# A change to a kernel

A Trainium2 kernel in raw Bass. Each change is traced through the code before it is run; then its result is given, and at the end why.

## The inputs

From the reference program:

~~~python
kernel_name = 'mk_prb_d1_jaxref_r8_7c9216'
~~~

The reference program's inputs, by name, type and shape:

~~~text
L0_attn_x: float32 [1, 2048, 256]
L0_attn_Wqkv: float32 [768, 256]
L0_attn_Wout: float32 [256, 256]
L0_ffn_gate_w: float32 [32, 256]
L0_ffn_w11: float32 [32, 128, 256]
L0_ffn_w33: float32 [32, 128, 256]
L0_ffn_w22: float32 [32, 256, 128]
L0_ffn_sw1: float32 [256, 256]
L0_ffn_sw2: float32 [256, 256]
L0_ffn_sw3: float32 [256, 256]
~~~

## The kernel

This version passes the check below. Parts that the changes do not touch are left out, as marked.

~~~python
from contextlib import ExitStack
import numpy as np
import concourse.bass as bass
from concourse import mybir
ALU = mybir.AluOpType
ACT = mybir.ActivationFunctionType
AX = mybir.AxisListType
F32 = mybir.dt.float32
BF16 = mybir.dt.bfloat16
I32 = mybir.dt.int32
U32 = mybir.dt.uint32
F16 = mybir.dt.float16
P = 128
T = 2048
NT = T // P
D = 256
DC = D // P
H = 16
DH = D // H
HG = 4
NG = H // HG
GW = HG * DH
E = 32
INTER = 128
G = 8
EG = E // G
TOPK_G = 4
TOPK = 6
ROUTE_SCALE = 2.5
EPS = 1e-5
SLOT_TILES = T * TOPK // P + E
SLOTS = SLOT_TILES * P
ATTN_SCALE = DH ** -0.5
TERMS = 6
KQ = TERMS * DH
KM = KQ + 3
CH = 512
NCH = T // CH
TPC = CH // P
QT4 = NT // 4
NB = 4
FT = 4
XR = 8
HOT = 4
XW = D + E
AHEAD = 4
TOKENS_FROM, TOKENS_TO = 4, 21
EXPERTS_AT = (1, NCH - 1)
PROJECT_FROM = 146
VW = 32
MASKED = -1e30
SATURATED = 16.6355
GONE = -1e30
SENTINEL = 1e38
PICKED = 2e38
C_QK, C_V, C_G, C_U, C_L = 0, 2 * D, 3 * D, 4 * D, 5 * D
C_END = C_L + E
EARLY, LATE = slice(0, QT4), slice(QT4, NT)
HALF = NT // 2
def strips(g, c):
    return [("mx", g, c, t, j, p) for t in range(TPC * c, TPC * c + TPC) for j in range(HG // 2) for p in range(c + 1)]
def turns(g, c):
    return [(kind, g, j, c) for kind in ("q", "k") for j in range(HG // 2)]
def projections(tiles):
    order = [("oT", tiles[0])]
    for t in tiles:
        if t + 1 in tiles:
            order.append(("oT", t + 1))
        order.append(("oM", t))
    return order
def due(goals, at):
    upto = 0
    for (a0, n0), (a1, n1) in zip(goals, goals[1:]):
        if at > a0:
            upto = n0 + -(-(n1 - n0) * (min(at, a1) - a0) // (a1 - a0))
    return upto
def whole_order():
    key_blocks = [(g, c, kb) for g in range(NG) for c in range(NCH) for kb in range(TPC * (c + 1))]
    scores, score_goals = [], [(0, 0)]
    for c in range(1, NCH):
        scores += strips(0, c)
        score_goals.append((4 * (key_blocks.index((0, c, 0)) - 1), len(scores)))
    score_goals[-1] = (4 * (key_blocks.index((0, NCH - 1, 0)) - 1), len(scores))
    for g in range(1, NG):
        for c in range(NCH):
            scores += turns(g, c)
            scores += strips(g, c)
            if c == 1 and g + 1 < NG:
                scores.append(("prep", g + 1, 0))
        if g + 1 < NG:
            scores.append(("prep", g + 1, 1))
        score_goals.append((4 * (key_blocks.index((g, NCH - 1, 0)) - 1), len(scores)))
    tokens = [("tok", t) for t in range(NT)] + [("tokens",)]
    token_goals = [(0, 0), (4 * TOKENS_FROM, 0), (4 * TOKENS_TO, len(tokens))]
    ready = NT - TPC
    ends = projections(range(ready))
    end_goals = [(0, 0), (4 * PROJECT_FROM, 0), (4 * (len(key_blocks) - 1), len(ends))]
    order = [step for c in range(NCH) for step in turns(0, c)]
    opening = len(order)
    order += strips(0, 0) + [("mc", 0, 0), ("mt", 0, 0)]
    fills = [[scores, score_goals, 0], [tokens, token_goals, 0], [ends, end_goals, 0]]
    later = []
    at = 0
    def some(everything=False):
        nonlocal at
        at += 1
        for fill in fills:
            steps, goals, done = fill
            upto = len(steps) if everything else max(done, due(goals, at))
            for step in steps[done:upto]:
                order.append(step)
                if step[0] == "mx" and step == strips(step[1], step[2])[-1]:
                    order.append(("mc", *step[1:3]))
                    later.append((at + 2, ("mt", *step[1:3])))
            fill[2] = upto
        for when, step in [x for x in later if x[0] <= at]:
            order.append(step)
            later.remove((when, step))
    def values(pending):
        order.append(("pv", *pending))
        if pending[2] == TPC * (pending[1] + 1) - 1:
            order.append(("oe", *pending[:2]))
            later.append((at + 4, ("ot", *pending[:2])))
            if pending[1] == NCH - 1:
                order.append(("v4", pending[0] + 1))
    pending = None
    for g, c, kb in key_blocks:
        if (g, c, kb) == (*EXPERTS_AT, 0):
            values(pending)
            order.append(later.pop()[1])
            pending = None
            before = len(order)
        order.append(("st", g, c, kb, 0))
        some()
        order.append(("st", g, c, kb, 1))
        some()
        if pending:
            values(pending)
        order.append(("st", g, c, kb, 2))
        some()
        order.append(("st", g, c, kb, 3))
        some()
        pending = (g, c, kb)
    some(True)
    assert not later
    order += [("pv", *pending), ("oe", *pending[:2]), ("ot", *pending[:2])]
    return order[:opening], order[opening:before], order[before:] + projections(range(ready, NT))
def places(order, belongs):
    return {step: n for n, step in enumerate(step for step in order if belongs(step))}
def for_scalar(step):
    return step[0] in ("st", "q") or step[0] == "k" and step[1] == 0
def for_vector(step):
    return step[0] in ("mx", "mt", "ot", "oT", "oM") or step[0] == "k" and step[1] > 0
def parity(group):
    return group % 2
def layer(nc, x, wqkvT, sw1T, sw3T, gateT, sw2T, woutT, wexp, cos, sin, out):
    xn_dram = nc.dram_tensor("normed_rows", [T, XW], F32, kind="Internal").ap()
    yg_dram = nc.dram_tensor("expert_rows", [SLOTS, D], F32, kind="Internal").ap()
    opening, early, late = whole_order()
    order = opening + early + late
    A_AT, D_AT = places(order, for_scalar), places(order, for_vector)
    PV_AT = places(order, lambda step: step[0] == "pv")
    OE_AT = places(order, lambda step: step[0] == "oe")
    MC_AT = places(order, lambda step: step[0] == "mc")
    with ExitStack() as ctx:
        def sb(name, shape, dt=F32):
            return ctx.enter_context(nc.sbuf_tensor(name, shape, dt))
        def sem(name):
            return ctx.enter_context(nc.semaphore(name))
        d_ring = [ctx.enter_context(nc.psum_tensor(f"vector_banks{i}", [P, 2, 512], F32)) for i in range(2)]
        bank = [d_ring[0][:, 0, :], d_ring[0][:, 1, :], d_ring[1][:, 0, :], d_ring[1][:, 1, :]]
        bank += [ctx.enter_context(nc.psum_tensor(f"bank{i}", [P, 512], F32)) for i in range(4, 8)]
        a_ring = bank[4:6]
        pv_bank, gu_bank = bank[6], bank[7]
        def carve(region, words):
            at = 0
            def take(shape, dt=F32):
                nonlocal at
                n = int(np.prod(shape[1:])) * (2 if dt in (BF16, F16) else 4) // 4
                part = region[0:shape[0], at:at + n]
                at += n
                assert at <= words
                if dt != F32:
                    part = part.bitcast(dt)
                if len(shape) == 3:
                    part = part.rearrange("p (a b) -> p a b", b=shape[2])
                elif len(shape) == 4:
                    part = part.rearrange("p (a b c) -> p a b c", b=shape[2], c=shape[3])
                return part
            return take
        turned = sb("turned", [P, 2 * HG * T])
        probs = sb("probs", [P, 4 * 2 * CH])
        QW = HG * T // 2
        before = carve(turned[:, 0:2 * QW], 2 * QW)
        routing = carve(turned[:, 2 * QW:], 2 * QW)
        ffn = carve(turned[:, 3 * QW:], QW)
        before_probs = carve(probs, 4 * 2 * CH)
        ffn_probs = carve(probs, 4 * 2 * CH)
        res = sb("res", [P, NT, D])
        xn_all = sb("xn_all", [P, NT, D])
        qk_all = sb("qk_all", [P, NT, 2 * D])
        v_all = sb("v_all", [P, NT, D])
        o_all = v_all
        ident = sb("ident", [P, P])
        identb = sb("identb", [P, P], BF16)
        wcat = before_probs([P, DC, C_END])
        wout = sb("wout", [P, DC, D])
        sw2 = before_probs([P, DC, D])
        cos_sb = before([P, NT, 2 * DH])
        sin_sb = before([P, NT, 2 * DH])
        stat = before([P, NT, 6])
        mv = before([P, NT, 2])
        var = before([P, NT])
        root = before([P, NT])
        rstd = before([P, NT])
        newton = before([P, NT])
        xT = [before([P, DC, P]) for b in range(2)]
        rope_c = before([P, 2 * D])
        rope_s = before([P, 2 * D])
        th = [before([P, D]) for b in range(2)]
        g1 = [before([P, D]) for b in range(2)]
        u1 = [before([P, D]) for b in range(2)]
        hm = [before([P, D]) for b in range(2)]
        hb = [before([P, D]) for b in range(2)]
        hT = [before([P, DC, P]) for b in range(2)]
        logit = routing([P, NT, E])
        sig = routing([P, NT, E])
        key = routing([P, NT, E])
        gx = routing([P, NT, G + TOPK_G])
        ex = routing([P, NT, E + 8 - TOPK])
        top = routing([P, NT, 8])
        pick = routing([P, NT, E])
        pickb = routing([P, NT, E], BF16)
        lo_hot = [routing([P, TOPK, P], F16) for b in range(HOT)]
        hi_hot = [routing([P, TOPK, P], F16) for b in range(HOT)]
        row_i = routing([P, P], I32)
        count_from_0 = routing([P, P], F16)
        count_from_1 = routing([P, P], F16)
        token_i = routing([P, NT], I32)
        token = routing([P, NT])
        hi_i = routing([P, NT, TOPK], U32)
        hi = routing([P, NT, TOPK])
        lo1 = routing([P, NT, TOPK])
        wgt = routing([P, NT, E])
        wsum = sb("wsum", [P, NT])
        triu = sb("triu", [P, P], BF16)
        onesb = sb("onesb", [P, P], BF16)
        ones_e = routing([P, E])
        cnt = routing([P, E], I32)
        pad = routing([P, E])
        ends = sb("ends", [P, E])
        tile_at = sb("tile_at", [P, 1])
        tile_i = sb("tile_i", [P, 1], I32)
        owner = sb("owner", [P, 1])
        owner_cmp = routing([P, E])
        owner_row = sb("owner_row", [1, P], I32)
        ends_row = sb("ends_row", [1, E], I32)
        slot = sb("slot", [P, NT, 8])
        slot_i = sb("slot_i", [P, NT, TOPK], U32)
        tok_i = sb("tok_i", [P, SLOT_TILES], U32)
        slot_w = sb("slot_w", [P, SLOT_TILES])
        cat = [sb("cat_q", [P, NT, HG, KQ], BF16), sb("cat_k", [P, NT, HG, KM], BF16)]
        rem = sb("rem", [P, HALF, HG, DH])
        QK = turned[:, :].bitcast(BF16)
        def q_turned(rows, j, q0, w):
            return QK[rows, j * T + q0:j * T + q0 + w]
        def k_turned(par, rows, j, k0, w):
            at = (1 + par) * HG * T + j * T + k0
            return QK[rows, at:at + w]
        def two_heads(at, rows, j, c):
            return QK[rows, at + 2 * j * T:at + 2 * (j + 1) * T].rearrange("p (h q) -> p h q", q=T)[:, :, c * CH:(c + 1) * CH]
        V4 = sb("V4", [P, NT, HG, VW])
        PT = [probs[:, i * 2 * CH:(i + 1) * 2 * CH].rearrange("p (h q) -> p h q", q=CH) for i in range(4)]
        mask_q = sb("mask_q", [P, P], BF16)
        mask_k = sb("mask_k", [P, P], BF16)
        mpart = sb("mpart", [P, TPC, HG, NCH])
        mneg = sb("mneg", [P, TPC * HG])
        mrem = sb("mrem", [P, TPC * HG])
        mcat = sb("mcat", [P, TPC * HG, 3], BF16)
        oT = sb("oT", [P, CH])
        rden = sb("rden", [P, TPC, HG])
        wt = xn_all[:, 0:NB * 3, :].rearrange("p (b a) d -> p b (a d)", b=NB)
        wt_flat = xn_all[:, 0:NB * 3, :].rearrange("p a d -> p (a d)")
        xg = ffn([P, XR, XW])
        otT = [ffn([P, DC, P]) for b in range(2)]
        xgT = [ffn_probs([P, DC, P]) for b in range(2)]
        eth = [ffn_probs([P, INTER]) for b in range(2)]
        em = [ffn_probs([P, INTER]) for b in range(2)]
        eh = [ffn_probs([P, INTER]) for b in range(2)]
        ehT = [ffn_probs([P, P]) for b in range(2)]
        ysb = [ffn_probs([P, FT, D]) for b in range(2)]
        names = """x_in w_in tables_in w2_in xn_stored ident_made counts_made
            var_ready root_ready xn_ready qk_ready xT_psum xT_ready proj_done rope_done proj_read act_ready hT_psum hT_ready
            shared_done shared_added
            sig_exp pick_ready ranks_done owner_ready owner_psum owner_row_ready plan_ready slots_ready
            routed weights_stored hot_made hot_used tok_ready slot_w_made
            parts_ready vector_bank_full vector_bank_read scalar_bank_full scalar_bank_read
            v4_ready mcat_ready pv_done o_read
            exp_x_psum exp_x_ready gu_done gate_ready exp_h_ready exp_hT_psum exp_hT_ready y_done y_read weights_in written""".split()
        s = {n: sem(n) for n in names}
        rows_in = [sem(f"rows_in{b}") for b in range(XR)]
        y_stored = [sem(f"y_stored{b}") for b in range(2)]
        combined = [sem(f"combined{b}") for b in range(AHEAD)]
        block = ctx.enter_context(nc.Block())
        @block.sync
        def _(sp):
            def load_x(tiles):
                sp.dma_start(res[:, tiles, :], x[tiles.start * P:tiles.stop * P, :].rearrange("(t p) d -> p t d", p=P)
                             ).then_inc(s["x_in"], 16)
            load_x(EARLY)
            for dst, src, width in ((C_QK, wqkvT, 3 * D), (C_G, sw1T, D), (C_U, sw3T, D), (C_L, gateT, E)):
                sp.dma_start(wcat[:, :, dst:dst + width],
                             src.rearrange("(c p) n -> p c n", p=P)).then_inc(s["w_in"], 16)
            sp.dma_start(cos_sb[:, :, :], cos.rearrange("(t p) n -> p t n", p=P)).then_inc(s["tables_in"], 16)
            sp.dma_start(sin_sb[:, :, :], sin.rearrange("(t p) n -> p t n", p=P)).then_inc(s["tables_in"], 16)
            sp.wait_ge(s["x_in"], 16)
            load_x(LATE)
            sp.dma_start(sw2[:, :, :], sw2T.rearrange("(c p) n -> p c n", p=P)).then_inc(s["w2_in"], 16)
            sp.dma_start(wout[:, :, :], woutT.rearrange("(c p) n -> p c n", p=P)).then_inc(s["w2_in"], 16)
            for quarter in range(4):
                sp.wait_ge(s["xn_ready"], QT4 * (quarter + 1))
                rows = xn_dram[quarter * QT4 * P:(quarter + 1) * QT4 * P, :].rearrange("(t p) d -> p t d", p=P)
                sp.dma_start(rows[:, :, 0:D], xn_all[:, quarter * QT4:(quarter + 1) * QT4, :]).then_inc(s["xn_stored"], 16)
                sp.wait_ge(s["routed"], quarter + 1)
                sp.dma_start(rows[:, :, D:XW], wgt[:, quarter * QT4:(quarter + 1) * QT4, :]).then_inc(s["weights_stored"], 16)
            def load(e, b, first=False):
                if not first:
                    end = sp.value_load(ends_row[0:1, bass.ds(e - NB, 1)], min_val=1, max_val=SLOT_TILES + 1)
                if not first or b:
                    sp.wait_ge(s["weights_in"], 16 * e)
                if not first:
                    sp.wait_ge(s["y_done"], end)
                    e = sp.snap(e, min_val=0, max_val=E - 1)
                sp.dma_start(wt[:, b, :], wexp[bass.ds(e, 1), :, :].rearrange("e p n -> (e p) n")).then_inc(s["weights_in"], 16)
            sp.wait_ge(s["plan_ready"], 1)
            sp.wait_ge(s["xn_stored"], 16 * 4)
            for b in range(NB):
                load(b, b, True)
            with sp.Fori(1, E // NB) as i:
                for b in range(NB):
                    load(NB * i + b, b)
            for t in range(NT):
                sp.wait_ge(s["vector_bank_read"], D_AT["oM", t] + 1)
                sp.dma_start(out[t * P:(t + 1) * P, :], res[:, t, :]).then_inc(s["written"], 16)
            sp.wait_ge(s["written"], 16 * NT)
        @block.gpsimd
        def _(gp):
            gp.memset(V4[:, :, :, :], 0.0)
            gp.memset(ident[:, :], 0.0)
            gp.memset(identb[:, :], 0.0)
            gp.memset(mask_q[:, :], 0.0)
            gp.memset(mask_k[:, :], 0.0)
            gp.memset(triu[:, :], 1.0)
            gp.memset(onesb[:, :], 1.0)
            gp.memset(ones_e[:, :], 1.0)
            gp.memset(cat[1][:, :, :, KQ:KM], 1.0)
            gp.memset(gx[:, :, G:], SENTINEL)
            gp.memset(ex[:, :, E:], SENTINEL)
            gp.iota(tile_i[:, :], [[0, 1]], base=0, channel_multiplier=P)
            gp.iota(row_i[:, :], [[1, P]], base=0, channel_multiplier=0)
            gp.iota(token_i[:, :], [[P, NT]], base=0, channel_multiplier=1)
            gp.drain()
            gp.tensor_copy(count_from_0[:, :], row_i[:, :])
            gp.tensor_copy(token[:, :], token_i[:, :])
            gp.drain()
            gp.tensor_scalar(count_from_1[:, :], count_from_0[:, :], 1.0, None, ALU.add)
            gp.drain()
            gp.memset(V4[:, :, :, DH:DH + 1], 1.0)
            for m in (ident, identb):
                gp.affine_select(out=m[:, :], in_=m[:, :], compare_op=ALU.not_equal, fill=1.0, base=0,
                                 pattern=[[-1, P]], channel_multiplier=1)
            gp.affine_select(out=mask_q[:, :], in_=mask_q[:, :], compare_op=ALU.is_ge, fill=MASKED, base=0,
                             pattern=[[-1, P]], channel_multiplier=1)
            gp.affine_select(out=mask_k[:, :], in_=mask_k[:, :], compare_op=ALU.is_ge, fill=MASKED, base=0,
                             pattern=[[1, P]], channel_multiplier=-1)
            gp.affine_select(out=triu[:, :], in_=triu[:, :], compare_op=ALU.is_gt, fill=0.0, base=0,
                             pattern=[[1, P]], channel_multiplier=-1)
            gp.tensor_copy(tile_at[:, :], tile_i[:, :]).then_inc(s["ident_made"], 1)
            places = (((0, 1, 4), (2, 3), 5), ((0, 2, 5), (1, 3), 4))
            def prepare(g, tiles, signal=True):
                left = rem[:, 0:tiles.stop - tiles.start, :, :]
                for c, (his, mids, lo) in zip(range(2), places):
                    src = qk_all[:, tiles, bass.ds(g * GW + c * D, GW)].rearrange("p t (h d) -> p t h d", d=DH)
                    def part(n):
                        return cat[c][:, tiles, :, n * DH:(n + 1) * DH]
                    for n in his:
                        gp.tensor_copy(part(n), src)
                    gp.drain()
                    gp.tensor_tensor(left, src, part(his[0]), ALU.subtract)
                    gp.drain()
                    for n in mids:
                        gp.tensor_copy(part(n), left)
                    gp.drain()
                    last = gp.tensor_tensor(part(lo), left, part(mids[0]), ALU.subtract)
                    gp.drain()
                if signal:
                    last.then_inc(s["parts_ready"], 1)
            for quarter in range(4):
                gp.wait_ge(s["qk_ready"], QT4 * (quarter + 1))
                prepare(0, slice(QT4 * quarter, QT4 * (quarter + 1)), quarter % 2 == 1)
            def prepare_next(g, half):
                for ring, full in ((A_AT, "scalar_bank_full"), (D_AT, "vector_bank_full")):
                    read = [ring[step] for c in (2 * half, 2 * half + 1) for step in turns(g - 1, c) if step in ring]
                    if read:
                        gp.wait_ge(s[full], max(read) + 1)
                prepare(g, slice(HALF * half, HALF * (half + 1)))
            prepare_next(1, 0)
            gp.wait_ge(s["slots_ready"], 1)
            for t in range(NT):
                if t >= HOT:
                    gp.wait_ge(s["hot_used"], t - HOT + 1)
                for j in range(TOPK):
                    gp.tensor_scalar(lo_hot[t % HOT][:, j, :], count_from_1[:, :], lo1[:, t, j:j + 1], None, ALU.is_equal)
                    last = gp.tensor_scalar(hi_hot[t % HOT][:, j, :], count_from_0[:, :], hi[:, t, j:j + 1],
                                            token[:, t:t + 1], ALU.is_equal, ALU.mult)
                last.then_inc(s["hot_made"], 1)
            prepare_next(1, 1)
            prepare_next(2, 0)
            prepare_next(2, 1)
            gp.wait_ge(s["xn_stored"], 16 * 4)
            gp.wait_ge(s["weights_stored"], 16 * 4)
            gp.wait_ge(s["tok_ready"], 1)
            gp.wait_ge(s["plan_ready"], 1)
            def take_weights(n):
                e = gp.value_load(owner_row[0:1, n:n + 1], min_val=0, max_val=E - 1)
                gp.wait_ge(rows_in[n % XR], 16 * (n // XR + 1))
                gp.tensor_copy(slot_w[:, n:n + 1], xg[:, n % XR, bass.ds(D + e, 1)]).then_inc(s["slot_w_made"], 1)
            for n in range(SLOT_TILES):
                if n >= XR:
                    gp.wait_ge(s["exp_x_psum"], n - XR + 1)
                    gp.wait_ge(s["slot_w_made"], n - XR + 1)
                gp.indirect_dma_start(xg[:, n % XR, :], None, xn_dram,
                                      bass.IndirectOffsetOnAxis(ap=tok_i[:, n:n + 1], axis=0)).then_inc(rows_in[n % XR], 16)
                if n >= 3:
                    take_weights(n - 3)
            for n in range(SLOT_TILES - 3, SLOT_TILES):
                take_weights(n)
            for h in range(2):
                gp.wait_ge(y_stored[h], 16 * (SLOT_TILES // (2 * FT)))
            gp.wait_ge(s["shared_added"], NT)
            def combine(tiles):
                for j in range(TOPK):
                    for t in tiles:
                        if t >= AHEAD or j:
                            gp.wait_ge(combined[t % AHEAD], 16 * (TOPK * (t // AHEAD) + j))
                        gp.indirect_dma_start(res[:, t, :], None, yg_dram,
                                              bass.IndirectOffsetOnAxis(ap=slot_i[:, t, j:j + 1], axis=0),
                                              compute_op=ALU.add).then_inc(combined[t % AHEAD], 16)
            combine(range(0, 4))
            combine(range(4, 8))
            prepare_next(3, 0)
            combine(range(8, 12))
            prepare_next(3, 1)
            combine(range(12, 16))
        @block.scalar
        def _(act):
            A = nc.scalar.activation
            def copy(dst, src):
                return A(dst, src, ACT.Copy)
            def row_turned(t, b, early=False):
                act.wait_ge(s["xT_psum"], t + 1)
                if not early:
                    act.wait_ge(s["proj_done"], t - 1)
                copy(xT[b][:, :, :], bank[0][:, 0:D].rearrange("p (c n) -> p c n", n=P)).then_inc(s["xT_ready"], 1)
            def proj_read(t, b, early=False):
                act.wait_ge(s["proj_done"], t + 1)
                if not early:
                    act.wait_ge(s["act_ready"], t - 1)
                A(th[b][:, :], bank[3 + b][:, D:2 * D], ACT.Tanh, scale=0.5)
                copy(g1[b][:, :], bank[3 + b][:, D:2 * D])
                copy(v_all[:, bass.ds(t, 1), :].rearrange("p a n -> p (a n)"), bank[3 + b][:, 0:D])
                copy(u1[b][:, :], bank[5][:, 0:D])
                copy(logit[:, bass.ds(t, 1), :].rearrange("p a n -> p (a n)"), bank[5][:, D:D + E]).then_inc(s["proj_read"], 1)
            def hidden_turned(t, b, early=False):
                act.wait_ge(s["hT_psum"], t + 1)
                if not early:
                    act.wait_ge(s["shared_done"], t - 1)
                copy(hT[b][:, :, :], bank[7][:, 0:D].rearrange("p (c n) -> p c n", n=P)).then_inc(s["hT_ready"], 1)
            def gate_exp(quarter):
                act.drain()
                A(sig[:, bass.ds(QT4 * quarter, QT4), :], logit[:, bass.ds(QT4 * quarter, QT4), :], ACT.Exp,
                  scale=-1.0).then_inc(s["sig_exp"], 1)
            act.wait_ge(s["var_ready"], 1)
            A(root[:, EARLY], var[:, EARLY], ACT.Sqrt).then_inc(s["root_ready"], 1)
            row_turned(0, 0, True)
            for t in range(QT4):
                row_turned(t + 1, (t + 1) % 2, t + 1 < 2)
                proj_read(t, t % 2, t < 2)
                if t:
                    hidden_turned(t - 1, (t - 1) % 2, t - 1 < 2)
                if t == 1:
                    act.wait_ge(s["var_ready"], 2)
                    A(root[:, LATE], var[:, LATE], ACT.Sqrt).then_inc(s["root_ready"], 1)
            gate_exp(0)
            with act.Fori(1, 3) as quarter:
# ... lines 496 to 508 left out
            def take_v(group):
                copy(V4[:, :, :, 0:DH], v_all[:, :, group * GW:(group + 1) * GW].rearrange("p t (h d) -> p t h d", d=DH)
                     ).then_inc(s["v4_ready"], 1)
            def attend(steps, pvs, score_steps):
                for step in steps:
                    n = A_AT.get(step)
                    if step[0] in ("q", "k") and n is not None:
                        kind, g, j, c = step
                        at, rows = (0, KQ) if kind == "q" else ((1 + parity(g)) * HG * T, KM)
                        act.wait_ge(s["scalar_bank_full"], n + 1)
                        copy(two_heads(at, slice(0, rows), j, c),
                             a_ring[n % 2][0:rows, :].bitcast(BF16).rearrange("p (h q) -> p h q", q=CH)
                             ).then_inc(s["scalar_bank_read"], 1)
                    elif step[0] == "pv":
                        pvs += 1
                    elif step[0] == "oe":
                        _, g, c = step
                        act.wait_ge(s["pv_done"], pvs)
                        before_it = [x for x in OE_AT if OE_AT[x] == OE_AT[step] - 1]
                        if before_it:
                            act.wait_ge(s["vector_bank_full"], D_AT["ot", before_it[0][1], before_it[0][2]] + 1)
                        copy(oT[:, :], pv_bank[:, :]).then_inc(s["o_read"], 1)
                    elif step[0] == "st":
                        _, g, c, kb, h = step
                        width = min(CH, CH - (kb - TPC * c) * P)
                        v = score_steps
                        score_steps += 1
                        act.wait_ge(s["scalar_bank_full"], n + 1)
                        if pvs >= 2:
                            act.wait_ge(s["pv_done"], pvs - (h >= 2))
                        A(PT[v // 2 % 4][:, v % 2, 0:width], a_ring[n % 2][:, 0:width], ACT.Exp).then_inc(s["scalar_bank_read"], 1)
                    elif step[0] == "v4":
                        act.wait_ge(s["pv_done"], pvs)
                        take_v(step[1])
                return pvs, score_steps
# ... lines 544 to 546 left out
            def gate(n):
                act.wait_ge(s["gu_done"], n + 1)
                if n >= 2:
                    act.wait_ge(s["exp_h_ready"], n - 1)
                A(eth[n % 2][:, :], bank[2 + n % 2][:, 0:INTER], ACT.Tanh, scale=0.5).then_inc(s["gate_ready"], 1)
            def turn(n):
                act.wait_ge(s["exp_hT_psum"], n + 1)
                if n >= 2:
                    act.wait_ge(s["y_done"], n)
                copy(ehT[n % 2][:, :], bank[4 + n % 2][:, 0:P]).then_inc(s["exp_hT_ready"], 1)
            def keep_y(n):
                h = n // FT % 2
                act.wait_ge(s["y_done"], n + 2)
                if n % FT == 0 and n >= 2 * FT:
                    act.wait_ge(y_stored[h], 16 * (n // (2 * FT)))
                copy(ysb[h][:, n % FT, :], bank[6 + n % 2][:, 0:D]).then_inc(s["y_read"], 1)
                if n % FT == FT - 1:
                    act.wait_ge(s["y_read"], n + 1)
                    act.dma_start(yg_dram[(n - FT + 1) * P:(n + 1) * P, :].rearrange("(a p) d -> p a d", p=P),
                                  ysb[h][:, :, :]).then_inc(y_stored[h], 16)
# ... lines 567 to 577 left out
        def _(dve):
            V = nc.vector
            def norm(t):
                row = res[:, bass.ds(t, 1), :].rearrange("p a n -> p (a n)")
                V.tensor_scalar(xn_all[:, t, :], row, mv[:, bass.ds(t, 1), 0], rstd[:, bass.ds(t, 1)],
                                ALU.subtract, ALU.mult).then_inc(s["xn_ready"], 1)
# ... lines 584 to 600 left out
            def shared_act(t, b, early):
                dve.wait_ge(s["proj_read"], t + 1)
                if not early:
                    dve.wait_ge(s["hT_psum"], t - 1)
                V.scalar_tensor_tensor(out=hm[b][:, :], in0=th[b][:, :], scalar=1.0, in1=g1[b][:, :],
                                       op0=ALU.add, op1=ALU.mult)
                dve.drain()
                V.scalar_tensor_tensor(out=hb[b][:, :], in0=hm[b][:, :], scalar=0.5, in1=u1[b][:, :],
                                       op0=ALU.mult, op1=ALU.mult).then_inc(s["act_ready"], 1)
            def shared_add(t):
                dve.wait_ge(s["shared_done"], t + 1)
                row = res[:, bass.ds(t, 1), :].rearrange("p a n -> p (a n)")
                V.tensor_tensor(row, row, bank[6][:, 0:D], ALU.add).then_inc(s["shared_added"], 1)
# ... lines 614 to 708 left out
                                   in1=pad[:, :].unsqueeze(1).to_broadcast([P, NT, E]),
                                   op0=ALU.add, op1=ALU.add)
            dve.drain()
            V.tensor_scalar(owner[:, :], owner[:, :], float(E - 1), None, ALU.min).then_inc(s["owner_ready"], 1)
            V.tensor_tensor(key[:, :, :], key[:, :, :], pick[:, :, :], ALU.mult)
            dve.drain()
            for t in range(NT):
                V.max(out=slot[:, t, :], in_=key[:, t, :])
            dve.drain()
            V.tensor_scalar(slot_i[:, :, :], slot[:, :, 0:TOPK], 1.0, None, ALU.subtract)
            dve.drain()
            V.tensor_scalar(hi_i[:, :, :], slot_i[:, :, :], P.bit_length() - 1, None, ALU.arith_shift_right)
            dve.drain()
            V.tensor_scalar(hi[:, :, :], hi_i[:, :, :], 1.0, None, ALU.mult)
            dve.drain()
            V.scalar_tensor_tensor(out=lo1[:, :, :], in0=hi[:, :, :], scalar=-float(P), in1=slot[:, :, 0:TOPK],
                                   op0=ALU.mult, op1=ALU.add).then_inc(s["slots_ready"], 1)
            dve.wait_ge(s["owner_psum"], 1)
            V.tensor_copy(owner_row[0:1, :], bank[3][0:1, 256:256 + P]).then_inc(s["owner_row_ready"], 1)
            dve.drain()
            V.tensor_scalar(ends_row[0:1, :], ends[0:1, :], 1.0 / P, 1.0, ALU.mult, ALU.add).then_inc(s["plan_ready"], 1)
            def attend(steps):
                for step in steps:
                    n = D_AT.get(step)
                    ring = d_ring[n % 2] if n is not None else None
                    if step[0] == "mx":
                        _, g, c, t, j, p = step
                        w = CH if p < c else (t % TPC + 1) * P
                        dve.wait_ge(s["vector_bank_full"], n + 1)
                        V.tensor_reduce(mpart[:, t % TPC, 2 * j:2 * j + 2, p], ring[:, :, 0:w], AX.X,
                                        ALU.max).then_inc(s["vector_bank_read"], 1)
                    elif step[0] == "k" and n is not None:
                        _, g, j, c = step
                        dve.wait_ge(s["vector_bank_full"], n + 1)
                        V.tensor_copy(two_heads((1 + parity(g)) * HG * T, slice(0, KM), j, c),
                                      ring[0:KM, 0, :].bitcast(BF16).rearrange("p (h q) -> p h q", q=CH)
                                      ).then_inc(s["vector_bank_read"], 1)
                    elif step[0] == "mc":
                        c = step[2]
                        dve.drain()
                        V.tensor_reduce(mneg[:, :].rearrange("p (t h) -> p t h", h=HG), mpart[:, :, :, 0:c + 1], AX.X, ALU.max)
                        dve.drain()
                        V.tensor_scalar(mcat[:, :, 0], mneg[:, :], -1.0, None, ALU.mult)
                        dve.drain()
                        V.scalar_tensor_tensor(out=mrem[:, :], in0=mneg[:, :], scalar=-1.0, in1=mcat[:, :, 0],
                                               op0=ALU.mult, op1=ALU.subtract)
                        dve.drain()
                        V.tensor_copy(mcat[:, :, 1], mrem[:, :])
                        dve.drain()
                        V.tensor_tensor(mcat[:, :, 2], mrem[:, :], mcat[:, :, 1], ALU.subtract).then_inc(s["mcat_ready"], 1)
                    elif step[0] == "mt":
                        _, g, c = step
                        dve.wait_ge(s["vector_bank_full"], n + 1)
                        V.tensor_copy(QK[KQ:KM, 0:HG * T].rearrange("p (h q) -> p h q", q=T)[:, :, c * CH:(c + 1) * CH],
                                      ring[KQ:KM, :, :].rearrange("p a b -> p (a b)").bitcast(BF16).rearrange("p (h q) -> p h q", q=CH)
                                      ).then_inc(s["vector_bank_read"], 1)
                    elif step[0] == "oT":
                        t = step[1]
                        dve.wait_ge(s["vector_bank_full"], n + 1)
                        V.tensor_copy(otT[t % 2][:, :, :], ring[:, 0, 0:D].rearrange("p (c n) -> p c n", n=P)
                                      ).then_inc(s["vector_bank_read"], 1)
                    elif step[0] == "oM":
                        t = step[1]
                        dve.wait_ge(s["vector_bank_full"], n + 1)
                        dve.wait_ge(combined[t % TPC], 16 * TOPK * (t // TPC + 1))
                        V.tensor_tensor(res[:, t, :], res[:, t, :], ring[:, 0, 0:D], ALU.add).then_inc(s["vector_bank_read"], 1)
                    elif step[0] == "ot":
                        _, g, c = step
                        dve.wait_ge(s["vector_bank_full"], n + 1)
                        o4 = ring[:, 0, :].rearrange("p (t h v) -> p t h v", t=TPC, h=HG)
                        V.reciprocal(rden[:, :, :], o4[:, :, :, DH])
                        dve.drain()
                        V.tensor_tensor(o_all[:, TPC * c:TPC * (c + 1), g * GW:(g + 1) * GW].rearrange("p t (h d) -> p t h d", d=DH),
                                        o4[:, :, :, 0:DH], rden[:, :, :].unsqueeze(3).to_broadcast([P, TPC, HG, DH]),
                                        ALU.mult).then_inc(s["vector_bank_read"], 1)
                    elif step[0] == "tokens":
                        dve.wait_ge(s["hot_used"], NT)
                        V.tensor_copy(tok_i[:, :], gu_bank[:, 0:SLOT_TILES]).then_inc(s["tok_ready"], 1)
            attend(early)
            def rows(n):
                dve.wait_ge(s["exp_x_psum"], n + 1)
                if n >= 2:
                    dve.wait_ge(s["gu_done"], n - 1)
                V.tensor_copy(xgT[n % 2][:, :, :], bank[n % 2][:, 0:D].rearrange("p (c n) -> p c n", n=P)).then_inc(s["exp_x_ready"], 1)
            def gated(n):
                dve.wait_ge(s["gate_ready"], n + 1)
                if n >= 2:
                    dve.wait_ge(s["exp_hT_psum"], n - 1)
                V.scalar_tensor_tensor(out=em[n % 2][:, :], in0=eth[n % 2][:, :], scalar=1.0, in1=bank[2 + n % 2][:, 0:INTER],
                                       op0=ALU.add, op1=ALU.mult)
                dve.wait_ge(s["slot_w_made"], n + 1)
                dve.drain()
                V.scalar_tensor_tensor(out=eh[n % 2][:, :], in0=em[n % 2][:, :], scalar=slot_w[:, n:n + 1],
                                       in1=bank[2 + n % 2][:, INTER:2 * INTER],
                                       op0=ALU.mult, op1=ALU.mult).then_inc(s["exp_h_ready"], 1)
            for n in range(SLOT_TILES + 1):
                if n < SLOT_TILES:
                    rows(n)
                if n:
                    gated(n - 1)
            attend(late)
        @block.tensor
        def _(pe):
            mm = nc.tensor.matmul
            def turn(dst, src, eye):
                return nc.tensor.transpose(dst, src, eye)
            def turn_row(t, first=False):
                pe.wait_ge(s["xn_ready"], t + 1)
                if not first:
                    pe.wait_ge(s["xT_ready"], t)
                for c in range(DC):
                    last = turn(bank[0][:, c * P:(c + 1) * P], xn_all[:, t, c * P:(c + 1) * P], ident[:, :])
                last.then_inc(s["xT_psum"], 1)
            def proj(t, b, first=False, early=False):
                pe.wait_ge(s["xT_ready"], t + 1)
                if not early:
                    pe.wait_ge(s["rope_done"], t - 1)
                    pe.wait_ge(s["proj_read"], t - 1)
                for dst, c0, c1 in ((bank[1 + b], C_QK, C_V), (bank[3 + b], C_V, C_U), (bank[5], C_U, C_END)):
                    if c0 == C_U and not first:
                        pe.wait_ge(s["proj_read"], t)
                    for c in range(DC):
                        last = mm(dst[:, 0:c1 - c0], xT[b][:, c, :], wcat[:, c, c0:c1], start=c == 0, stop=c == DC - 1)
                last.then_inc(s["proj_done"], 1)
            def turn_hidden(t, b, first=False):
                pe.wait_ge(s["act_ready"], t + 1)
                if not first:
                    pe.wait_ge(s["hT_ready"], t)
                for c in range(DC):
                    last = turn(bank[7][:, c * P:(c + 1) * P], hb[b][:, c * P:(c + 1) * P], ident[:, :])
                last.then_inc(s["hT_psum"], 1)
            def shared_down(t, b, first=False):
                pe.wait_ge(s["hT_ready"], t + 1)
                if not first:
                    pe.wait_ge(s["shared_added"], t)
                for c in range(DC):
                    last = mm(bank[6][:, 0:D], hT[b][:, c, :], sw2[:, c, :], start=c == 0, stop=c == DC - 1)
                last.then_inc(s["shared_done"], 1)
            pe.wait_ge(s["ident_made"], 1)
            turn_row(0, True)
            pe.wait_ge(s["w_in"], 16 * 4)
            for t in range(4):
                turn_row(t + 1)
                proj(t, t % 2, t == 0, t < 2)
                if t == 2:
                    pe.wait_ge(s["w2_in"], 16 * 2)
                if t >= 2:
                    shared_down(t - 2, t % 2, t == 2)
                if t:
                    turn_hidden(t - 1, (t - 1) % 2, t == 1)
            for t in range(4, NT - 2):
                turn_row(t + 1)
                proj(t, t % 2)
                shared_down(t - 2, t % 2)
                turn_hidden(t - 1, (t - 1) % 2)
            for t in (NT - 2, NT - 1):
                if t + 1 < NT:
# ... lines 866 to 873 left out
            def weights(k):
                if k not in expert_of:
                    expert_of[k] = pe.value_load(owner_row[0:1, k:k + 1])
                return expert_of[k]
            def attend(steps):
                for step in steps:
# ... lines 880 to 898 left out
                    elif step[0] == "mx":
# ... lines 900 to 913 left out
                        last.then_inc(full, 1)
                    elif step[0] == "mt":
                        _, g, c = step
                        pe.wait_ge(s["mcat_ready"], MC_AT["mc", g, c] + 1)
# ... lines 918 to 923 left out
                    elif step[0] == "st":
                        _, g, c, kb, h = step
                        off = max(0, kb - TPC * c) * P
                        if kb == 0 and h == 0:
                            pe.wait_ge(s["vector_bank_read"], D_AT["mt", g, c] + 1)
                        diag = kb >= TPC * c
                        last = mm(ring[:, 0:CH - off], k_turned(parity(g), slice(0, KM), h, kb * P, P),
# ... lines 931 to 966 left out
                    elif step[0] == "tok":
                        t = step[1]
                        pe.wait_ge(s["hot_made"], t + 1)
                        for j in range(TOPK):
                            last = mm(gu_bank[:, 0:SLOT_TILES], lo_hot[t % HOT][:, j, :], hi_hot[t % HOT][:, j, :],
                                      start=t == 0 and j == 0, stop=t == NT - 1 and j == TOPK - 1)
                        last.then_inc(s["hot_used"], 1)
            pe.wait_ge(s["pick_ready"], 4)
# ... lines 975 to 992 left out
            def rows(n):
                pe.wait_ge(rows_in[n % XR], 16 * (n // XR + 1))
                for c in range(DC):
                    last = turn(bank[n % 2][:, c * P:(c + 1) * P], xg[:, n % XR, c * P:(c + 1) * P], ident[:, :])
                last.then_inc(s["exp_x_psum"], 1)
            def gate_up(n):
                e = weights(n)
                pe.wait_ge(s["exp_x_ready"], n + 1)
                pe.wait_ge(s["weights_in"], (e & (E - 1)) * 16 + 16)
                at = e % NB * (3 * D)
                for c in range(DC):
                    last = mm(bank[2 + n % 2][:, 0:2 * INTER], xgT[n % 2][:, c, :], wt_flat[:, bass.ds(at + c * D, D)],
                              start=c == 0, stop=c == DC - 1)
                last.then_inc(s["gu_done"], 1)
            def hidden(n):
                pe.wait_ge(s["exp_h_ready"], n + 1)
                turn(bank[4 + n % 2][:, 0:P], eh[n % 2][:, :], ident[:, :]).then_inc(s["exp_hT_psum"], 1)
            def down(n):
                at = weights(n) % NB * (3 * D)
                pe.wait_ge(s["exp_hT_ready"], n + 1)
                if n >= 2:
                    pe.wait_ge(s["y_read"], n - 1)
                mm(bank[6 + n % 2][:, 0:D], ehT[n % 2][:, :], wt_flat[:, bass.ds(at + 2 * D, D)],
                   start=True, stop=True).then_inc(s["y_done"], 1)
            pe.sem_inc(s["y_done"], 1)
# ... lines 1018 to 1028 left out
def rope_tables():
    inv = (np.float32(1.0) / np.float32(10000.0) ** (np.arange(0, DH, 2, dtype=np.float32) / np.float32(DH))).astype(np.float32)
    ang = np.outer(np.arange(T, dtype=np.float32), inv).astype(np.float32)
    ang = np.concatenate([ang, ang], axis=1).astype(np.float64)
    sign = np.where(np.arange(DH) % 2 == 0, -1.0, 1.0)
    c, n = np.cos(ang), np.sin(ang) * sign
    return (np.concatenate([c * ATTN_SCALE, c], 1).astype(np.float32),
            np.concatenate([n * ATTN_SCALE, n], 1).astype(np.float32))
def kernel(L0_attn_x, L0_attn_Wqkv, L0_attn_Wout, L0_ffn_gate_w, L0_ffn_w11, L0_ffn_w33, L0_ffn_w22,
# ... lines 1038 to 1040 left out
    def lay(a):
        return np.ascontiguousarray(a)
# ... lines 1043 to 1058 left out
    args = [nc.dram_tensor(n, a.shape, mybir.dt.from_np(a.dtype), kind="ExternalInput").ap() for n, a in arrays.items()]
    out = nc.dram_tensor("out", [T, D], F32, kind="ExternalOutput").ap()
# ... lines 1061 to 1064 left out
~~~

## The check

Each version is built for the chip and then run in the instruction-level simulator with its race detector on. The run must end, and the outputs must be finite and agree with the reference within bounds. A version can fail by a data race, a semaphore race, a deadlock, NaN or inf, wrong values, a read of memory that it has not written, or a refusal by the build. The simulator fills memory that was never written with NaN and refuses most reads of bytes that still belong to an earlier tile.

## Change 1, to the kernel above

~~~diff
--- before.py
+++ after.py
@@ -44,7 +44,7 @@
 HOT = 4
 XW = D + E
 AHEAD = 4
-TOKENS_FROM, TOKENS_TO = 4, 21
+TOKENS_FROM, TOKENS_TO = 7, 48
 EXPERTS_AT = (1, NCH - 1)
 PROJECT_FROM = 146
 VW = 32
@@ -89,7 +89,7 @@
                 scores.append(("prep", g + 1, 0))
         if g + 1 < NG:
             scores.append(("prep", g + 1, 1))
-        score_goals.append((4 * (key_blocks.index((g, NCH - 1, 0)) - 1), len(scores)))
+        score_goals.append((4 * (key_blocks.index((g, NCH - 1, 0)) - 2), len(scores)))
     tokens = [("tok", t) for t in range(NT)] + [("tokens",)]
     token_goals = [(0, 0), (4 * TOKENS_FROM, 0), (4 * TOKENS_TO, len(tokens))]
     ready = NT - TPC
@@ -111,7 +111,7 @@
                 order.append(step)
                 if step[0] == "mx" and step == strips(step[1], step[2])[-1]:
                     order.append(("mc", *step[1:3]))
-                    later.append((at + 2, ("mt", *step[1:3])))
+                    later.append((at + 4, ("mt", *step[1:3])))
             fill[2] = upto
         for when, step in [x for x in later if x[0] <= at]:
             order.append(step)
@@ -405,6 +405,7 @@
                         gp.wait_ge(s[full], max(read) + 1)
                 prepare(g, slice(HALF * half, HALF * (half + 1)))
             prepare_next(1, 0)
+            prepare_next(1, 1)
             gp.wait_ge(s["slots_ready"], 1)
             for t in range(NT):
                 if t >= HOT:
@@ -414,7 +415,6 @@
                     last = gp.tensor_scalar(hi_hot[t % HOT][:, j, :], count_from_0[:, :], hi[:, t, j:j + 1],
                                             token[:, t:t + 1], ALU.is_equal, ALU.mult)
                 last.then_inc(s["hot_made"], 1)
-            prepare_next(1, 1)
             prepare_next(2, 0)
             prepare_next(2, 1)
             gp.wait_ge(s["xn_stored"], 16 * 4)
~~~

### Trace

1. The diff in order.
   - `TOKENS_FROM, TOKENS_TO = 7, 48`: spreads the `tok` steps; touches `lo_hot`, `hi_hot`, `gu_bank`, `hot_made`, `hot_used`, `tok_ready`.
   - Score goals for g ≥ 1 end one key block earlier: moves `turns`, `strips`, `prep`.
   - `at + 4`: delays `mt`; touches `mcat` and rows KQ:KM of `QK`.
   - `prepare_next(1, 1)` moves ahead of the hot loop: `cat`, `rem`, `parts_ready`.

2. Numbers for the order. Each group has 4+8+12+16 = 40 key blocks, with four `some()` calls per block. The group 0 goals are (12, 44, 92). Group 1 now ends at 4*(64-2) = 248, group 2 at 408, group 3 at 568. Group 1 has 16 turns, 80 strips and 2 preps: 98 steps over 92..248. The 17 token steps run over 28..192; before, they ran over 16..84 and ended before any group 1 step.

3. Does the later `mt` still precede its `st`? Last strips: (0,1) falls at 12, so `mt` falls at 16, and `st(0,1,0,0)` is appended after call 16. (0,2): 43, `mt` 47, `st` after 48. (0,3): 91, 95, 96. (1,3): 245, 249, 256. (2,3): 405, 409, 416. (3,3): 567, 571, 576. All fit. At `EXPERTS_AT`, call 256, no `mt` is left in `later`, so `later.pop()` takes the `ot`. `mcat` is not rewritten early: after (0,3) at 95 the next `mc` is (1,0) at 110.

4. Do earlier turns overwrite a live q chunk? `turns(1,3)` start at 190 and `st(0,3)` ends at 160; `turns(2,3)` at 348 against 320; `turns(3,3)` at 509 against 480. The Trainium skill (TensorE page) states that matmuls start and complete in program order, and the copy waits on the later turn's `scalar_bank_full`. This closes.

5. Does the moved `prepare_next(1, 1)` block? It waits for reads of `turns(0,2)` and `turns(0,3)`, all placed in the opening ahead of any `tok`. It signals `parts_ready` in the same sequence as before. The tensor turn code is left out. The first prep falls at 143, with 12 tokens issued by call 142; hot tile 15 needs `hot_used` 15-4+1 = 12, so the hot loop could finish even there. No cycle appears in the printed lines.

6. Do the stretched tokens share bytes with group 1? `routing = carve(turned[:, 2 * QW:], 2 * QW)` with QW = 4*2048/2 = 4096 words. Words taken before `lo_hot`: logit 512, sig 512, key 512, gx 192, ex 544, top 128, pick 512, pickb 256, total 3168. Each `lo_hot` is 6*128 fp16 = 384 words: [0] at 3168..3552, [1] at 3552..3936, [2] at 3936..4320, [3] at 4320..4704.

7. Group 1 keys: `two_heads((1 + parity(g)) * HG * T, ...)` starts at bf16 element 2*4*2048 = 16384, word 8192 = 2*QW, exactly the base of `routing`. Head h, chunk c covers words 1024h+256c, 256 long. The step ("k", 1, 1, 0) writes heads 2 and 3; head 3 chunk 0 is 3072..3328, on partitions 0..98. It overlaps `lo_hot[0]` in 3168..3328.

8. When? That k turn is score step 4: 98*(at-92)/156 > 3 gives call 97. Tokens issued by then: ceil(17*69/164) = 8, tiles 0..7. Tile 8 uses `lo_hot[0]` again, and its `tok` falls at 106. Tile 12 uses it once more. Under the old goal all tokens were over by 84.

9. Is the pair ordered? Pool writes tile 8 into `lo_hot[0]` after `gp.wait_ge(s["hot_used"], t - HOT + 1)`, value 5. Vector copies k after `dve.wait_ge(s["vector_bank_full"], n + 1)`. Pool waits on no vector read of this step here, and vector waits on no `hot_made`. Tensor's wait for `hot_made` 9 comes with tok 8, after the k turn was issued, so it does not place the Pool write before the vector write. The two writes are unordered. If Pool is first, tok 8 multiplies by key bits; if later, the keys are spoiled.

10. Other places: chunk 1, head 3 (3328..3584) hits `lo_hot[0]` and `lo_hot[1]`; chunk 2 (3584..3840) hits `lo_hot[1]`. `hi_hot` starts at 4704, outside the key region.

11. Weighing: goals, `mt` delay and the Pool move close. The aliasing of `lo_hot[0]` with group 1's keys is fixed by the layout and the unordered writes do not depend on timing. Wrong token indices would follow, but the forecast is a data race in SBUF, met first.

Verdict before the run: it fails with a data race (chance of passing: 3 in 100).

### Result

The version failed with a data race.

~~~text
RaceCondition: Single-core race (core 0)
WRITE(turned) without proper synchronization with prior op WRITE(turned) which is Pool instruction #210, but this WRITE is only synchronized with Pool instructions through #209.
Prior Instruction I-509 :  PL TensorScalarPtr wait:S[hot_used]>=5 out=[dt.float16@turned_set+22720:[[32768, 128], [1, 128]]] in=[dt.float16@turned_set+29248:[[32768, 128], [1, 128]], dt.float32@turned_set+14960:[[16384, 128], [1, 1]]] op0=AluOpType.is_equal reverse0=False op1=AluOpType.bypass reverse1=False apply_transpose=False is_tensor_scalar_addr=False is_scalar_tensor_tensor=False is_tensor_tensor_scan=False negate_second_output=False 
Current Instruction I-8068 : DVE TensorCopy wait:S[vector_bank_full]>=88 out=[dt.bfloat16@turned_set+20480:[[32768, 99], [2048, 2], [1, 512]]] in=[dt.bfloat16@vector_banks1_set:[[2048, 99], [1, 1024]]]  update:S[vector_bank_read]++1
~~~

## Trying a fix

Steps 6 to 9 found this: prior Pool I-509, waiting `hot_used` >= 5, writes tile 8 into `lo_hot[0]` at byte 22720 within its half of `turned`; DVE I-8068 copies keys over it. Every `tok` must precede group 1's first score step, after call 92: `TOKENS_TO` = 23.

~~~diff
--- before.py
+++ after.py
@@ -45,5 +45,5 @@
 XW = D + E
 AHEAD = 4
-TOKENS_FROM, TOKENS_TO = 7, 48
+TOKENS_FROM, TOKENS_TO = 7, 23
 EXPERTS_AT = (1, NCH - 1)
 PROJECT_FROM = 146
~~~

All 17 token steps fall by call 92; the first group 1 step falls at 93. Tensor waits for `hot_made` 16 before it issues that key turn, and Vector waits for the turn's `vector_bank_full`, so every hot write and read precedes the key copy. The later start, goal shift, `mt` delay and Pool move stay. The denser tokens finish before any `prep`. The left-out `turns` waits carry the remaining risk, of a second fault hidden so far. Chance of passing: 90 in 100.

The patched version passed the check.

The run confirms that the shorter window removes the race; it was not run on a chip. This is a cure, but `TOKENS_TO` 23 gives up the whole spread: 64 calls instead of 164, and fewer than the 68 of the first kernel. Only the later start stays. The shared bytes stay, so a check tying `TOKENS_TO` to group 1 would help. "at byte 22720 within its half" is false: it is an fp16 element of `turned`, word 11360. "Every `tok` must precede" is too strict. With the group 1 goals as they stand, tile 12's must precede the key turn at call 97 (`lo_hot[0]`), tile 13's the one of chunk 1 at call 116 (`lo_hot[1]`) and tile 14's the one of chunk 3 at call 194 (`lo_hot[2]`). Tile 15 uses `lo_hot[3]`, which lies outside the keys.

## Why change 1 failed

The rule that decides is in the code and the message: two engines write the same bytes with no semaphore chain between them. In the first kernel the same aliasing was safe. Its last `tok` fell at call 77, before any group 1 turn, so the wait on `vector_bank_full` implied all sixteen `hot_made`. A chip would be exposed too, since the Trainium skill's architecture page calls unsynchronized access to one memory a real hazard; not run.

The trace in hindsight. The trace's forecast was right, and steps 6 to 9 decided it. The wait `vector_bank_full>=88` agrees with their key turn: 80 `mx`, 4 `mt`, 2 `ot` and one earlier key copy precede it. Step 10 stops at chunk 2; chunk 3 (3840 to 4096) also shares bytes with `lo_hot[1]` and `lo_hot[2]`, but its turns start at call 190, after the last `tok` at call 173, so that overlap was ordered. Step 5 leaned on unprinted lines and said so; step 9's order of key turn and `tok` rests on the step list, as tensor's turn lines are left out. The runs settle that the pair was unordered and that the other hunks pass together in the patched version; none was run alone.

To carry over. When steps are rescheduled later in a kernel that carves several buffers from one region, compute which buffers they keep alive and check each against writers that used to start after them, following the semaphore chain.
